# A change to a kernel

A Trainium2 kernel in raw Bass. Each change is traced through the code before it is run; then its result is given, and at the end why.

## The inputs

The reference program's inputs, by name, type and shape:

~~~text
x: float32 [3125, 256]
src: int32 [50000]
dst: int32 [50000]
L0_gnn_W: float32 [256, 256]
L0_gnn_bias: float32 [256]
L0_gnn_gamma: float32 [256]
L0_gnn_beta: float32 [256]
L0_ffn_router_w1: float32 [256, 128]
L0_ffn_router_b1: float32 [128]
L0_ffn_router_w2: float32 [128, 6]
L0_ffn_router_b2: float32 [6]
L0_ffn_expert_w1: float32 [6, 256, 256]
L0_ffn_expert_b1: float32 [6, 256]
L0_ffn_expert_w2: float32 [6, 256, 256]
L0_ffn_expert_b2: float32 [6, 256]
L0_ffn_expert_w3: float32 [6, 256, 256]
L0_ffn_expert_b3: float32 [6, 256]
~~~

## The kernel

This version passes the check below. Parts that the changes do not touch are left out, as marked.

~~~python
import concourse.bass as bass
from concourse import mybir
from contextlib import ExitStack
fp32 = mybir.dt.float32
fp16 = mybir.dt.float16
f32r = mybir.dt.float32r
i32 = mybir.dt.int32
ALU = mybir.AluOpType
ACT = mybir.ActivationFunctionType
AX = mybir.AxisListType
N, D, E = 3125, 256, 50000
P = 128
NT = -(-N // P)
FULL = N // P
LAST = N - FULL * P
DH = D // P
EP, EC = 125, 400
WIN = 16
KCH = 3
CAP = KCH * P
CNT = NT * WIN
GW = 32
GN = GW * WIN
NG = N // GN
# ... lines 25 to 33 stand in the diff
def build(nc, x, src, dst, W, bias, gamma, beta, rw1, rb1, rw2, rb2, w1, b1, w2, b2, w3, b3, out):
    ctx, ctx1, ctx2 = ExitStack(), ExitStack(), ExitStack()
    with ctx:
        def sb(name, shape, dt, scope=ctx):
            return scope.enter_context(nc.sbuf_tensor(name, shape, dt))
        def ps(name, shape, scope=ctx, dt=fp32):
            return scope.enter_context(nc.psum_tensor(name, shape, dt))
# ... lines 41 to 60 stand in the diff
        wgcn = sb("wgcn", [P, DH, D], fp32, ctx1)
        biasT = sb("biasT", [P, DH], fp32, ctx1)
        iota_i = sb("iota_i", [P, GN], i32, ctx1)
        iota_h = sb("iota_h", [P, CNT], fp16, ctx1)
# ... lines 65 to 73 stand in the diff
        dsti = sb("dsti", [EP, EC], i32, ctx1)
        nexti = sb("nexti", [EP, EC], i32, ctx1)
        ti = sb("ti", [EP, 4, EC], i32, ctx1)
        dstlo = sb("dstlo", [EP, EC], fp32, ctx1)
        dsthi = sb("dsthi", [EP, EC], fp32, ctx1)
        pack = sb("pack", [EP, EC, 2], fp32, ctx1)
        padk = sb("padk", [P, 6], fp32, ctx1)
        desc = sb("desc", [EP, EC], fp32, ctx1)
        descs = sb("descs", [EP, 1], fp32, ctx1)
        mv = sb("mv", [P, NT, 2], fp32, ctx1)
        st6 = sb("st6", [P, NT, 6], fp32, ctx1)
        rstd = sb("rstd", [P, NT], fp32, ctx1)
# ... lines 86 to 95 stand in the diff
        dinvz = sb("dinvz", [P, NT], fp32, ctx1)
        dstf = sb("dstf", [EP, EC], fp32, ctx1)
        goff_i = sb("goff_i", [P, NG + 1], i32, ctx1)
        gkey = sb("gkey", [EP, 1], fp32, ctx1)
        gidx = sb("gidx", [EP, 1], i32, ctx1)
        diag4 = C[:, 1, :, :].rearrange("p a b -> p (a b)").bitcast(fp32)[:, 0:(NG + 1) * GN].rearrange("p (g n) -> p g n", n=GN)
# ... lines 102 to 125 stand in the diff
        s_stat = sem("stats_ready")
        g_zero, g_xst, g_xsd = sem("gen_z_zeroed"), sem("gen_xs_staged"), sem("gen_xs_in_dram")
        g_row, g_oh, g_mm, g_add, g_y, g_u, g_idx, g_idx2 = (sem("gen_rows_gathered"), sem("gen_onehot_ready"), sem("gen_product_done"),
                                              sem("gen_z_added"), sem("gen_y_done"), sem("gen_u_ready"), sem("gen_index_ready"), sem("gen_key_ready"))
        g_turn = sem("gen_turn")
        windows = NG * GW + TAILW
        def parity(g):
            return g % 2 if isinstance(g, int) else bass.ds(g % 2, 1)
        def agg_at(g, m, cols):
            return agg[:, bass.ds(GN * g + m * NPAD, cols)]
# ... lines 136 to 143 stand in the diff
            sp.dma_start(wgcn[:], W.rearrange("(k p) n -> p k n", p=P)).then_inc(s_wt, 16)
            with nc.allow_non_contiguous_dma(reason="bias, one value per partition"):
                sp.dma_start(biasT[:], bias.rearrange("(k p) -> p k", p=P)).then_inc(s_wt, 16)
# ... lines 147 to 167 stand in the diff
            sp.wait_ge(s_oh, GW * (NG - 1) + BK)
            load_keys(GW * NG, TAILW, 0)
        @block.gpsimd
# ... lines 171 to 182 stand in the diff
            gp.wait_ge(s_flag, 1)
            general = gp.value_load(flag[0:1, 0:1], min_val=0, max_val=2 * E)
            with gp.If(general > 0):
                gp.wait_ge(g_xst, 1)
                gp.dma_start(xs_d.rearrange("(t p) d -> p t d", p=P), gen_xs[:, :].rearrange("p (t d) -> p t d", t=NT)).then_inc(g_xsd, 16)
                gp.wait_ge(g_xsd, 16)
                with gp.Fori(0, NG + 1) as g:
                    with gp.Fori(0, EC) as c:
                        gp.wait_ge(g_add, (EC + 1) * g + c + 1)
                        nc.gpsimd.tensor_copy(gidx[:], srci[:, bass.ds(c, 1)]).then_inc(g_idx, 1)
                        gp.wait_ge(g_idx, EC * g + c + 1)
                        gp.sem_inc(g_turn, 1)
                        gp.indirect_dma_start(out=gen_rows, out_offset=None, in_=xs_d[:, :],
                                              in_offset=bass.IndirectOffsetOnAxis(ap=gidx[:, 0:1], axis=0)).then_inc(g_row, 16)
        @block.scalar
        def _(act):
            act.dma_start(xx[:, 0:FULL, :], x[0:FULL * P, :].rearrange("(t p) d -> p t d", p=P)).then_inc(s_x, 16)
            act.wait_ge(s_cst, 2)
# ... lines 201 to 206 stand in the diff
                act.wait_ge(s_dbmm, g + 1)
                cols = GN if g < NG else P
                nc.scalar.activation(dinvb[:, GN * g:GN * g + cols], psZ[g % 2][:, 0:cols], ACT.Copy).then_inc(s_dinvb, 1)
            def evict_z(g, h, cols):
                act.wait_ge(s_z, 2 * g + h + 1)
                nc.scalar.activation(zbuf[:, h, 0:cols], psZ[h][:, 0:cols], ACT.Copy).then_inc(s_zev, 1)
            def add_bias(g, cols):
                for m in range(DH):
                    act.wait_ge(s_yev, 2 * g + m + 1)
                    at = agg_at(g, m, cols)
                    nc.scalar.activation(at, ubuf[:, m, 0:cols], ACT.Identity, bias=biasT[:, m:m + 1]).then_inc(s_agg, 1)
            def step(g, wins, sums, lagged, cols, zcols=GN):
                for w in range(wins):
                    act.wait_ge(s_cnt, GW * g + w + 1)
                    nc.scalar.activation(C[:, parity(g), :, WIN * w:WIN * w + WIN],
                                         psC[w % 4][:, 0:CNT].rearrange("p (s n) -> p s n", s=NT), ACT.Copy).then_inc(s_cev, 1)
                    if isinstance(g, int) and g == 0 and w < NT:
                        if w == 0:
# ... lines 225 to 242 stand in the diff
            step(1, GW, True, False, GN)
            act.wait_ge(s_xs, NT)
            act.wait_ge(s_xn, NT)
            with act.Fori(2, NG) as g:
                step(g, GW, True, True, GN)
            step(NG, TAILW, True, True, GN)
            step(NG + 1, 0, True, True, GN, TAILN)
            add_bias(NG, TAILN)
        @block.vector
        def _(dve):
            chain = [0]
            def link(ins):
                chain[0] += 1
                ins.then_inc(s_dve, 1)
                dve.wait_ge(s_dve, chain[0])
            nc.vector.memset(eps1[:], EPS)
            nc.vector.memset(ones[:], 1.0)
            nc.vector.memset(padk[:], -float(CNT * (windows + 1)))
            nc.vector.memset(xx[:, FULL, :], 0.0).then_inc(s_cst, 1)
            dve.wait_ge(s_cst, 2)
            nc.vector.tensor_copy(iota_h[:], iota_i[:, 0:CNT])
            nc.vector.tensor_copy(win_off[:], win_i[:])
            nc.vector.tensor_scalar(ident16[:], diff_i[:], 0.0, None, ALU.is_equal)
# ... lines 266 to 272 stand in the diff
            link(nc.vector.tensor_scalar(ti[:, 3, :], srci[:], P - 1, None, ALU.bitwise_and))
# ... lines 274 to 289 stand in the diff
            link(last)
# ... lines 291 to 319 stand in the diff
            link(nc.vector.tensor_scalar(dinvs[:], dinv[:], XSCALE, None, ALU.mult))
            for g in range(NG + 1):
                k = 4 if g < NG else 1
                ins = nc.vector.tensor_tensor(diag4[:, g, 0:k * P].rearrange("p (k n) -> p k n", k=k),
                                              identf[:].unsqueeze(1).to_broadcast([P, k, P]),
                                              dinvz[:, 4 * g:4 * g + k].unsqueeze(2).to_broadcast([P, k, P]), ALU.mult)
# ... lines 326 to 328 left out
            dve.wait_ge(s_flagmm, 1)
            nc.vector.tensor_copy(flag[:], psY[0][0:1, 16:17]).then_inc(s_flag, 1)
            def neighbour_u(g, cols):
                for m in range(DH):
                    dve.wait_ge(s_y, 2 * g + m + 1)
                    nc.vector.tensor_tensor(ubuf[:, m, 0:cols], psY[m][:, 0:cols], dinvb[:, bass.ds(GN * g, cols)],
                                            ALU.mult).then_inc(s_yev, 1)
            def norm_stats(g, cols):
                for m in range(DH):
                    dve.wait_ge(s_agg, 2 * g + m + 1)
                    nc.vector.bn_stats(stats[:, m, bass.ds(g, 1), :].rearrange("p a b -> p (a b)"), agg_at(g, m, cols)).then_inc(s_stat, 1)
            def step(g, wins, lagged):
                for w in range(wins):
                    at, slot = GW * g + w, w // BK
                    if w % BK == 0:
                        n = min(BK, wins)
                        dve.wait_ge(s_ek[slot], 16 * BK * g + 16 * n)
                        if not (isinstance(g, int) and g == 0):
                            dve.wait_ge(s_oh, GW * (g - 1) + BK * (slot + 1))
# ... lines 348 to 354 stand in the diff
                    for k in range(KCH):
                        nc.vector.tensor_scalar(oh_src[:, r, k, :], iota_h[:, 0:P], ekeys[:, slot, w % BK, k, 0:1], None, ALU.is_equal)
                        last = nc.vector.tensor_scalar(oh_key[:, r, k, :], iota_h[:], wkeys[:, slot, w % BK, k:k + 1], None, ALU.is_equal)
                    last.then_inc(s_oh, 1)
                    if isinstance(g, int) and g == 0 and 4 <= w < NT + 4:
                        t = w - 4
# ... lines 361 to 367 stand in the diff
                if lagged and wins < GW:
                    neighbour_u(g - 2, GN)
                    norm_stats(g - 2, GN)
            step(0, GW, False)
            step(1, GW, False)
            with dve.Fori(2, NG) as g:
                step(g, GW, True)
            step(NG, TAILW, True)
            step(NG + 1, 0, True)
            neighbour_u(NG, TAILN)
            norm_stats(NG, N - NG * GN)
            general = dve.value_load(flag[0:1, 0:1], min_val=0, max_val=2 * E)
            with dve.If(general > 0):
                dve.wait_ge(s_stat, 2 * (NG + 1))
                nc.vector.tensor_tensor(gen_xs[:, :], xs[:, 0, :, :].rearrange("p t d -> p (t d)"),
                                        xs[:, 1, :, :].rearrange("p t d -> p (t d)"), ALU.add).then_inc(g_xst, 1)
                def gen_group(g, cols, valid):
                    base = (EC + 1) * g
                    dve.wait_ge(g_mm, base + 1)
                    nc.vector.tensor_copy(zbuf[:, 0, 0:cols], psZ[0][:, 0:cols])
                    nc.vector.tensor_copy(zbuf[:, 1, 0:cols], psZ[1][:, 0:cols]).then_inc(g_add, 1)
                    with dve.Fori(0, EC) as c:
                        dve.wait_ge(g_add, base + c + 1)
                        nc.vector.tensor_tensor(gkey[:], dstf[:, bass.ds(c, 1)], goff_i[0:EP, bass.ds(g, 1)], ALU.add).then_inc(g_idx2, 1)
                        dve.wait_ge(g_idx2, EC * g + c + 1)
                        nc.vector.tensor_scalar(gen_oh[:, 0:cols], iota_i[0:EP, 0:cols], gkey[:, 0:1], None, ALU.is_equal).then_inc(g_oh, 1)
# ... lines 394 to 400 stand in the diff
                        dve.wait_ge(g_u, 4 * g + 2 * m + 1)
                        nc.vector.tensor_scalar(at, at, biasT[:, m:m + 1], None, ALU.add).then_inc(g_u, 1)
                        dve.wait_ge(g_u, 4 * g + 2 * m + 2)
                        nc.vector.bn_stats(stats[:, m, bass.ds(g, 1), :].rearrange("p a b -> p (a b)"), agg_at(g, m, valid))
                with dve.Fori(0, NG) as g:
                    gen_group(g, GN, GN)
# ... lines 407 to 428 stand in the diff
                if g >= 2:
                    pe.wait_ge(s_dinvb, g - 1)
                nc.tensor.matmul(psZ[g % 2][:, 0:cols], ones[:], diag4[:, g, 0:cols], start=True, stop=True).then_inc(s_dbmm, 1)
            pe.wait_ge(s_dinvb, NG + 1)
            def sum_parts(g, h, cols, tiles):
                parts = [(p, s) for p in range(2) for s in range(NT)]
                for i, (p, s) in enumerate(parts):
                    yield dict(out=psZ[h][:, 0:cols], lhsT=xs[:, p, s, P * h:P * h + P], rhs=C[:, parity(g), s, 0:cols],
                               start=(i == 0), stop=False)
                for j in range(tiles):
                    n = min(P, cols - P * j)
                    for p in range(2):
                        t = bass.ds(4 * g + j, 1)
# ... lines 442 to 453 stand in the diff
                    if m is None:
                        return
                    final = m["stop"]
# ... lines 457 to 463 stand in the diff
                for w in range(wins):
                    pe.wait_ge(s_oh, GW * g + w + 1)
                    if not (isinstance(g, int) and g == 0 and w < 4):
                        pe.wait_ge(s_cev, GW * g + w - 3)
                    for k in range(KCH):
# ... lines 469 to 500 stand in the diff
                    base = (EC + 1) * g
                    for h in range(DH):
                        for j in range(tiles):
                            n = min(P, cols - P * j)
                            for p in range(2):
                                t = bass.ds(4 * g + j, 1)
                                last = nc.tensor.matmul(psZ[h][:, P * j:P * j + n], xs[:, p, t, P * h:P * h + P].rearrange("p a b -> p (a b)"),
                                                        ident16[:, 0:n], start=(p == 0 and j == 0), stop=(j == tiles - 1 and p == 1))
                    last.then_inc(g_mm, 1)
                    with pe.Fori(0, EC) as c:
                        pe.wait_ge(g_row, 16 * (EC * g + c) + 16)
                        pe.wait_ge(g_oh, EC * g + c + 1)
                        for h in range(DH):
# ... lines 514 to 522 stand in the diff
                gen_group(NG, TAILN, 1)
        ctx1.close()
        fh = sb("fh", [P, DH, NPAD], f32r, ctx2)
        fl = sb("fl", [P, DH, NPAD], f32r, ctx2)
        wraw = sb("wraw", [P, 2, 3, DH, D], fp32, ctx2)
        wh = sb("wh", [P, 2, 3, DH, D], f32r, ctx2)
# ... lines 529 to 546 left out
        rank_i, rank = sb("rank_i", [P, NEXP], i32, ctx2), sb("rank", [P, NEXP], fp32, ctx2)
# ... lines 548 to 550 left out
        t_w, t_raw = sem("small_weights_loaded"), [sem(f"raw_weights_loaded{i}") for i in range(2)]
        t_act, t_pe, t_gp = sem("act_turn"), sem("pe_turn"), sem("pool_turn")
        t_dve = sem("dve_chain")
        t_bnv, t_bns, t_bn = sem("bn_var_ready"), sem("bn_std_ready"), sem("bn_ready")
        t_relu, t_tr, t_x1 = sem("relu_ready"), sem("y_transposed"), sem("x1_ready")
        t_v2, t_s2, t_f, t_ft, t_fh, t_fl = (sem("ln_var_ready"), sem("ln_std_ready"), sem("f_ready"), sem("f_transposed"),
                                             sem("f_hi_ready"), sem("f_ready_T"))
        t_rw, t_rh, t_rhs, t_lg = sem("router_weights_split"), sem("router_hidden_done"), sem("router_hidden_ready"), sem("logits_done")
        t_sub, t_exp, t_dm, t_e2, t_gate = (sem("logits_shifted"), sem("exp_ready"), sem("gap_ready"), sem("gap_exp_ready"), sem("gates_ready"))
        t_split, t_wsplit, t_rank = sem("weights_hi_ready"), sem("weights_split"), sem("rank_ready")
        t_l, t_r, t_h = [sem(f"layer{i}_done") for i in (1, 2)], [sem(f"layer{i}_relu_ready") for i in (1, 2)], [sem(f"layer{i}_parts_ready") for i in (1, 2)]
        t_l3, t_comb = sem("layer3_done"), sem("outputs_combined")
        t_gt, t_gts, t_b3, t_fin, t_out = sem("gates_transposed"), sem("gates_T_ready"), sem("b3_done"), sem("output_ready"), sem("output_stored")
        UNITS = NG + 1
# ... lines 565 to 568 left out
        def rows_of(t):
            return P if t < FULL else TAILN
# ... lines 571 to 573 left out
        def relu_unit(what, e, q, X, layer):
            unit_slot[0] = X
            what(e, 2 * q + X, layer, GN)
        def tail_unit(what, e, layer):
            what(e, NG, layer, TAILN)
        def gate_t(t, r):
            return gate[0:r, :, t]
        def three(into, pairs):
            last = None
            terms = [(a[i], b[j]) for a, b in pairs for i, j in ((0, 0), (0, 1), (1, 0))]
            for n, (a, b) in enumerate(terms):
                last = nc.tensor.matmul(into, a, b, start=(n == 0), stop=(n == len(terms) - 1))
            return last
        block2 = ctx2.enter_context(nc.Block())
        @block2.sync
        def _(sp):
# ... lines 590 to 598 left out
            sp.dma_start(rb2b[:], rb2.rearrange("(o n) -> o n", o=1).to_broadcast([P, NEXP])).then_inc(t_w, 16)
            sp.dma_start(b3s[:], b3).then_inc(t_w, 16)
            def load_expert(e, slot):
                for i, w in enumerate((w1, w2, w3)):
                    sp.dma_start(wraw[:, slot, i, :, :], w[bass.ds(e, 1), :, :].rearrange("e (k p) n -> p (e k) n", p=P)).then_inc(t_raw[slot], 16)
            load_expert(0, 0)
            load_expert(1, 1)
            with sp.Fori(1, NEXP // 2) as pair:
                for slot in range(2):
                    sp.wait_ge(t_wsplit, 2 * pair + slot - 1)
                    sp.sem_inc(s_turn, 1)
                    load_expert(2 * pair + slot, slot)
            for g in range(UNITS):
                sp.wait_ge(t_fin, 4 * g + tiles_of(g))
                if g < NG:
                    sp.dma_start(out[GN * g:GN * (g + 1), :].rearrange("(t p) d -> p t d", p=P), xx[:, 4 * g:4 * g + 4, :]).then_inc(t_out, 16)
                else:
                    sp.dma_start(out[FULL * P:N, :], xx[0:LAST, FULL, :]).then_inc(t_out, 16)
            sp.wait_ge(t_out, 16 * UNITS)
        @block2.gpsimd
        def _(gp):
            nc.gpsimd.iota(rank_i[:], pattern=[[-1, NEXP]], base=NEXP, channel_multiplier=0).then_inc(t_rank, 1)
# ... lines 621 to 639 left out
        def _(act):
# ... lines 641 to 643 left out
            for g in range(UNITS):
                cols = GN if g < NG else TAILN
                for m in range(DH):
                    at = agg[:, m * NPAD + GN * g:m * NPAD + GN * g + cols]
# ... lines 648 to 666 left out
            def relu_parts(e, g, layer, cols):
                u, X = UNITS * e + g, 0 if cols < GN else slot_of(g)
# ... lines 669 to 687 left out
        def _(dve):
            chain = [0]
            def link(ins):
                chain[0] += 1
                ins.then_inc(t_dve, 1)
                dve.wait_ge(t_dve, chain[0])
            for m in range(DH):
                last = nc.vector.bn_aggr(mvb[:, m, :], stats[:, m, :, :].rearrange("p a b -> p (a b)"))
# ... lines 696 to 712 left out
            for t in range(NT):
                last = nc.vector.bn_aggr(mv2[:, t, :], st6b[:, t, :])
# ... lines 715 to 717 left out
            for g in range(UNITS + 1):
                if g < UNITS:
                    if g >= 2:
                        dve.wait_ge(t_ft, g - 1)
                    for j in range(tiles_of(g)):
                        t = 4 * g + j
                        last = nc.vector.tensor_scalar(ftok[:, t % 8, :], xx[:, t, :], mv2[:, t, 0:1], rstd2[:, t:t + 1], ALU.subtract, ALU.mult)
                    last.then_inc(t_f, 1)
                if g >= 1:
                    cols = GN if g - 1 < NG else TAILN
                    for m in range(DH):
                        at = slice(GN * (g - 1), GN * (g - 1) + cols)
# ... lines 730 to 766 left out
            def low_part(e, g, layer, cols):
                u, X = UNITS * e + g, 0 if cols < GN else slot_of(g)
# ... lines 769 to 772 left out
            def combine(e, t, b, ahead, rows=P):
                v = NT * e + t
                dve.wait_ge(t_l3, v + ahead + 1)
                at = xx[0:rows, bass.ds(t, 1), :].rearrange("p a b -> p (a b)")
# ... lines 777 to 797 left out
        def _(pe):
            for t in range(NT):
# ... lines 800 to 804 left out
                for m in range(DH):
                    last = nc.tensor.transpose(bank[2 * (g % 2) + (t % 4) // 2][0:r, D * (t % 2) + P * m:D * (t % 2) + P * m + P],
# ... lines 807 to 809 left out
            for g in range(UNITS + 2):
                if g < UNITS:
# ... lines 812 to 814 left out
                    for m in range(DH):
                        for j in range(tiles_of(g)):
                            t = 4 * g + j
                            r = rows_of(t)
                            last = nc.tensor.transpose(bank[4 + 2 * (g % 2) + m][:, P * j:P * j + r], ftok[0:r, t % 8, P * m:P * m + P], identf[0:r, 0:r])
                    last.then_inc(t_ft, 1)
                if 1 <= g <= UNITS:
                    k_, cols = g - 1, GN if g - 1 < NG else TAILN
                    at = slice(GN * k_, GN * k_ + cols)
# ... lines 824 to 829 left out
                if g >= 2:
                    k_ = g - 2
                    pe.wait_ge(t_rhs, k_ + 1)
                    for j in range(tiles_of(k_)):
                        t = 4 * k_ + j
                        r = rows_of(t)
                        last = nc.tensor.matmul(bank[2][0:r, 8 * t:8 * t + NEXP], rhb[:, k_ % 2, P * j:P * j + r], rw2s[:], start=True, stop=True)
                    last.then_inc(t_lg, 1)
            pe.wait_ge(t_sub, 1)
            def layer_unit(e, g, layer, cols):
                X = 0 if cols < GN else slot_of(g)
# ... lines 841 to 874 left out
            for g in range(UNITS):
# ... lines 876 to 878 left out
                for j in range(n):
                    t = 4 * g + j
                    r = rows_of(t)
                    last = nc.tensor.transpose(bank[g % 2][0:NEXP, P * j:P * j + r], gate_t(t, r), identf[0:r, 0:r])
# ... lines 883 to 912 left out
~~~

## The check

Each version is built for the chip and then run in the instruction-level simulator with its race detector on. The run must end, and the outputs must be finite and agree with the reference within bounds. A version can fail by a data race, a semaphore race, a deadlock, NaN or inf, wrong values, a read of memory that it has not written, or a refusal by the build. The simulator fills memory that was never written with NaN and refuses most reads of bytes that still belong to an earlier tile.

## Change 1, to the kernel above

~~~diff
--- before.py
+++ after.py
@@ -25,9 +25,12 @@
 TAILW = -(-(N - NG * GN) // WIN)
 TAILN = TAILW * WIN
 NPAD = NG * GN + TAILN
-BK = 16
+BK = 8
+NS = GW // BK
 OHR = 4
-HR = 16
+HR = 20
+HLO = 64
+HHI = NT * P // HLO
 NEXP, H, RH = 6, 256, 128
 EPS = 1e-5
 XSCALE = 256.0
@@ -41,20 +44,20 @@
         def sem(name):
             return ctx.enter_context(nc.semaphore(name))
         keys_d = nc.dram_tensor("keys_d", [(E + CAP) * 2], fp32, kind="Internal").ap()
-        starts_d = nc.dram_tensor("starts_d", [NT * 8], i32, kind="Internal").ap()
         xs_d = nc.dram_tensor("xs_d", [NT * P, D], fp32, kind="Internal").ap()
         xx = sb("xx", [P, NT, D], fp32)
         agg = sb("agg", [P, NT * D], fp32)
         xn = agg[:, :].rearrange("p (t d) -> p t d", t=NT)
         stats = sb("stats", [P, DH, NG + 1, 6], fp32)
         identf = sb("identf", [P, P], fp32)
+        nmr = sb("nmr", [P, NT], fp32)
         eps1 = sb("eps1", [P, 1], fp32)
         C = sb("C", [P, 2, NT, GN], fp16, ctx1)
         xs = sb("xs", [P, 2, NT, D], fp16, ctx1)
         oh_src = sb("oh_src", [P, OHR, KCH, P], fp16, ctx1)
         oh_key = sb("oh_key", [P, OHR, KCH, CNT], fp16, ctx1)
-        ekeys = sb("ekeys", [P, 2, BK, KCH, 2], fp32, ctx1)
-        wkeys = sb("wkeys", [P, 2, BK, KCH], fp32, ctx1)
+        ekeys = sb("ekeys", [P, NS, BK, KCH, 2], fp32, ctx1)
+        wkeys = sb("wkeys", [P, NS, BK, KCH], fp32, ctx1)
         dinvb = sb("dinvb", [P, NT * P], fp32, ctx1)
         zbuf = sb("zbuf", [P, DH, GN], fp32, ctx1)
         ubuf = sb("ubuf", [P, DH, GN], fp32, ctx1)
@@ -65,9 +68,9 @@
         win_i = sb("win_i", [P, NG * GW + TAILW], i32, ctx1)
         win_off = sb("win_off", [P, NG * GW + TAILW], fp32, ctx1)
         diff_i = sb("diff_i", [P, P], i32, ctx1)
-        mask_i = sb("mask_i", [P, 9], i32, ctx1)
+        mask_i = sb("mask_i", [P, 8], i32, ctx1)
         ident16 = sb("ident16", [P, P], fp16, ctx1)
-        below = sb("below", [P, 9], fp32, ctx1)
+        below = sb("below", [P, 8], fp32, ctx1)
         upper = sb("upper", [NT, NT], fp32, ctx1)
         ones = sb("ones", [P, P], fp32, ctx1)
         srci = sb("srci", [EP, EC], i32, ctx1)
@@ -86,10 +89,10 @@
         deg = sb("deg", [P, NT], fp32, ctx1)
         dinv = sb("dinv", [P, NT], fp32, ctx1)
         dinvs = sb("dinvs", [P, NT], fp32, ctx1)
-        cum = sb("cum", [NT, 9], fp32, ctx1)
-        over = sb("over", [NT, 8], fp32, ctx1)
-        overs = sb("overs", [NT, 1], fp32, ctx1)
-        starti = sb("starti", [NT, 8], i32, ctx1)
+        total = sb("total", [NT, 1], fp32, ctx1)
+        rowf = sb("rowf", [1, NT * 8], fp32, ctx1)
+        over = sb("over", [1, NT * 8 - 1], fp32, ctx1)
+        overs = sb("overs", [1, 1], fp32, ctx1)
         row = sb("row", [1, NT * 8], i32, ctx1)
         flag = sb("flag", [1, 1], i32, ctx1)
         degr = sb("degr", [P, NT], fp32, ctx1)
@@ -102,24 +105,25 @@
         gen_oh = C[0:EP, 0, :, :].rearrange("p a b -> p (a b)").bitcast(fp32)[:, 0:GN]
         gen_xs = C[:, 1, :, :].rearrange("p a b -> p (a b)").bitcast(fp32)
         gen_rows = ubuf[0:EP, 0, 0:D]
-        hist_lo = C[0:EP, 0, 0:4, :].rearrange("p a b -> p (a b)").rearrange("p (r n) -> p r n", n=P)
-        hist_hi = C[0:EP, 1, :, :].rearrange("p a b -> p (a b)")[:, 0:EC * NT].rearrange("p (c n) -> p c n", n=NT)
+        hist = C[0:EP, 0, :, :].rearrange("p a b -> p (a b)")
+        hist_lo = hist[:, 0:2 * HR * HLO].rearrange("p (s r n) -> p s r n", s=2, n=HLO)
+        hist_hi = hist[:, 2 * HR * HLO:2 * HR * (HLO + HHI)].rearrange("p (s r n) -> p s r n", s=2, n=HHI)
         psC = [ps(f"psC{i}", [P, 512], ctx1) for i in range(4)]
         psZ = [ps(f"psZ{i}", [P, 512], ctx1) for i in range(2)]
         psY = [ps(f"psY{i}", [P, 512], ctx1) for i in range(2)]
-        s_edge, s_x, s_wt, s_cst = sem("edges_loaded"), sem("x_loaded"), sem("weights_loaded"), sem("constants_ready")
+        s_dst, s_edge, s_x, s_wt, s_cst = sem("dst_loaded"), sem("edges_loaded"), sem("x_loaded"), sem("weights_loaded"), sem("constants_ready")
         s_dve = sem("dve_step")
         s_packed, s_keys = sem("keys_packed"), sem("keys_in_dram")
         s_hoh, s_hmm = sem("degree_onehots_ready"), sem("degree_chunks_done")
         s_deg, s_cum, s_pref, s_flagmm = sem("deg_ready"), sem("cum_done"), sem("prefix_done"), sem("flag_done")
-        s_cumsb, s_start, s_sd, s_row = sem("cum_in_sbuf"), sem("starts_ready"), sem("starts_in_dram"), sem("row_loaded")
+        s_cumsb, s_row, s_over = sem("totals_in_sbuf"), sem("window_starts_ready"), sem("full_windows_counted")
         s_flag = sem("flag_ready")
         s_var, s_std, s_rstd, s_xn, s_sqd = sem("var_ready"), sem("std_ready"), sem("rstd_ready"), sem("xn_ready"), sem("sqrt_deg_ready")
         s_pool = sem("pool_step")
         s_dinv, s_xhi, s_xs = sem("dinv_ready"), sem("xs_hi_ready"), sem("xs_ready")
         s_diag, s_dbmm, s_dinvb = sem("diag_ready"), sem("dinv_row_done"), sem("dinv_row_ready")
         s_turn = sem("key_loads_turn")
-        s_ek = [sem(f"edge_keys_loaded{i}") for i in range(2)]
+        s_ek = [sem(f"edge_keys_loaded{i}") for i in range(NS)]
         s_wk = sem("window_keys_ready")
         s_oh, s_cnt, s_cev = sem("onehots_ready"), sem("counts_done"), sem("counts_evicted")
         s_z, s_zev, s_y, s_yev, s_agg = sem("z_done"), sem("z_evicted"), sem("y_done"), sem("y_evicted"), sem("agg_ready")
@@ -136,8 +140,8 @@
         block = ctx1.enter_context(nc.Block())
         @block.sync
         def _(sp):
+            sp.dma_start(dsti[:], dst.rearrange("(p c) -> p c", p=EP)).then_inc(s_dst, 16)
             sp.dma_start(srci[:], src.rearrange("(p c) -> p c", p=EP)).then_inc(s_edge, 16)
-            sp.dma_start(dsti[:], dst.rearrange("(p c) -> p c", p=EP)).then_inc(s_edge, 16)
             sp.dma_start(nexti[0:EP - 1, :], dst[1:1 + (EP - 1) * EC].rearrange("(p c) -> p c", p=EP - 1)).then_inc(s_edge, 16)
             sp.dma_start(nexti[EP - 1:EP, 0:EC - 1], dst[1 + (EP - 1) * EC:E].rearrange("(p c) -> p c", p=1)).then_inc(s_edge, 16)
             sp.dma_start(nexti[EP - 1:EP, EC - 1:EC], dst[E - 1:E].rearrange("(p c) -> p c", p=1)).then_inc(s_edge, 16)
@@ -147,21 +151,17 @@
             sp.wait_ge(s_packed, 2)
             sp.dma_start(keys_d[0:2 * E].rearrange("(p c) -> p c", p=EP), pack[:].rearrange("p c k -> p (c k)")).then_inc(s_keys, 16)
             sp.dma_start(keys_d[2 * E:2 * (E + CAP)].rearrange("(p c) -> p c", p=P), padk[:]).then_inc(s_keys, 16)
-            sp.wait_ge(s_start, 1)
-            sp.dma_start(starts_d.rearrange("(p c) -> p c", p=NT), starti[:]).then_inc(s_sd, 16)
-            sp.wait_ge(s_sd, 16)
-            sp.dma_start(row[:], starts_d.rearrange("(p c) -> p c", p=1)).then_inc(s_row, 16)
             sp.wait_ge(s_keys, 32)
-            sp.wait_ge(s_row, 16)
+            sp.wait_ge(s_row, 1)
             def load_keys(first, count, slot):
                 with sp.Fori(0, count) as w:
                     at = sp.value_load(row[0:1, bass.ds(first + w, 1)], min_val=0, max_val=E)
                     sp.dma_start(ekeys[:, slot, bass.ds(w, 1), :, :].rearrange("p w k c -> p (w k c)"),
                                  keys_d[bass.ds(2 * at, 2 * CAP)].rearrange("(p c) -> p c", p=P)).then_inc(s_ek[slot], 16)
-            load_keys(0, BK, 0)
-            load_keys(BK, BK, 1)
+            for slot in range(NS):
+                load_keys(BK * slot, BK, slot)
             with sp.Fori(1, NG) as g:
-                for slot in range(2):
+                for slot in range(NS):
                     sp.wait_ge(s_oh, GW * (g - 1) + BK * (slot + 1))
                     sp.sem_inc(s_turn, 1)
                     load_keys(GW * g + BK * slot, BK, slot)
@@ -171,12 +171,9 @@
         def _(gp):
             nc.gpsimd.iota(iota_i[:], pattern=[[1, GN]], base=0, channel_multiplier=0)
             nc.gpsimd.iota(diff_i[:], pattern=[[1, P]], base=0, channel_multiplier=-1)
-            nc.gpsimd.iota(mask_i[:], pattern=[[WIN, 9]], base=0, channel_multiplier=-1)
+            nc.gpsimd.iota(mask_i[:], pattern=[[WIN, 8]], base=0, channel_multiplier=-1)
             nc.gpsimd.iota(goff_i[:], pattern=[[-GN, NG + 1]], base=0, channel_multiplier=0)
             nc.gpsimd.iota(win_i[:], pattern=[[CNT, windows]], base=0, channel_multiplier=0).then_inc(s_cst, 1)
-            gp.wait_ge(s_rstd, 1)
-            for t in range(NT):
-                nc.gpsimd.tensor_scalar(xn[:, t, :], xx[:, t, :], mv[:, t, 0:1], rstd[:, t:t + 1], ALU.subtract, ALU.mult).then_inc(s_pool, 1)
             for t in range(NT):
                 gp.wait_ge(s_pool, t + 1)
                 nc.gpsimd.tensor_tensor(xx[:, t, :], xx[:, t, :], xn[:, t, :], ALU.add).then_inc(s_xn, 1)
@@ -201,6 +198,9 @@
             act.dma_start(xx[0:LAST, FULL, :], x[FULL * P:N, :]).then_inc(s_x, 16)
             act.wait_ge(s_var, 1)
             nc.scalar.activation(rstd[:], mv[:, :, 1], ACT.Sqrt, bias=eps1[:]).then_inc(s_std, 1)
+            act.wait_ge(s_rstd, 1)
+            for t in range(NT):
+                nc.scalar.activation(xn[:, t, :], xx[:, t, :], ACT.Identity, bias=nmr[:, t:t + 1], scale=rstd[:, t:t + 1]).then_inc(s_pool, 1)
             act.wait_ge(s_deg, 1)
             nc.scalar.activation(dinv[:], deg[:], ACT.Sqrt).then_inc(s_sqd, 1)
             for g in range(NG + 1):
@@ -225,18 +225,17 @@
                             act.wait_ge(s_dinv, 1)
                             act.wait_ge(s_pool, NT)
                         nc.scalar.activation(xs[:, 0, w, :], xn[:, w, :], ACT.Copy, scale=dinvs[:, w:w + 1]).then_inc(s_xhi, 1)
-                    if w == 8 and lagged:
+                    if w == 12 and lagged:
                         add_bias(g - 2, GN)
                     if sums and w == 17:
                         if lagged:
                             act.wait_ge(s_y, 2 * (g - 1))
                         evict_z(g - 1, 0, zcols)
-                    if sums and w == 29:
-                        evict_z(g - 1, 1, zcols)
+                    if lagged and w == 1:
+                        evict_z(g - 2, 1, GN)
                 if wins < GW:
-                    if lagged:
-                        add_bias(g - 2, GN)
-                        act.wait_ge(s_y, 2 * (g - 1))
+                    add_bias(g - 2, GN)
+                    act.wait_ge(s_y, 2 * (g - 1))
                     evict_z(g - 1, 0, zcols)
                     evict_z(g - 1, 1, zcols)
             step(0, GW, False, False, GN)
@@ -266,7 +265,12 @@
             nc.vector.tensor_scalar(identf[:], diff_i[:], 0.0, None, ALU.is_equal)
             nc.vector.tensor_scalar(below[:], mask_i[:], 0.0, None, ALU.is_gt)
             nc.vector.tensor_scalar(upper[:], diff_i[0:NT, 0:NT], 0.0, None, ALU.is_gt)
-            dve.wait_ge(s_edge, 80)
+            dve.wait_ge(s_dst, 16)
+            nc.vector.tensor_scalar(ti[:, 0, :], dsti[:], HLO - 1, None, ALU.bitwise_and)
+            link(nc.vector.tensor_scalar(ti[:, 1, :], dsti[:], 6, None, ALU.logical_shift_right))
+            nc.vector.tensor_copy(dstlo[:], ti[:, 0, :])
+            link(nc.vector.tensor_copy(dsthi[:], ti[:, 1, :]))
+            dve.wait_ge(s_edge, 64)
             nc.vector.tensor_scalar(ti[:, 0, :], srci[:], 7, 4, ALU.logical_shift_right, ALU.logical_shift_left)
             nc.vector.tensor_scalar(ti[:, 1, :], dsti[:], 4, None, ALU.logical_shift_right)
             nc.vector.tensor_scalar(ti[:, 2, :], dsti[:], WIN - 1, None, ALU.bitwise_and)
@@ -274,16 +278,6 @@
             nc.vector.tensor_copy(pack[:, :, 0], ti[:, 3, :]).then_inc(s_packed, 1)
             link(nc.vector.scalar_tensor_tensor(dstf[:], ti[:, 1, :], float(CNT), ti[:, 0, :], ALU.mult, ALU.add))
             nc.vector.tensor_tensor(pack[:, :, 1], dstf[:], ti[:, 2, :], ALU.add).then_inc(s_packed, 1)
-            dve.wait_ge(s_packed, 2)
-            nc.vector.tensor_scalar(ti[:, 0, :], dsti[:], P - 1, None, ALU.bitwise_and)
-            nc.vector.tensor_copy(dstf[:], dsti[:])
-            link(nc.vector.tensor_scalar(ti[:, 1, :], dsti[:], 7, None, ALU.logical_shift_right))
-            nc.vector.tensor_copy(dstlo[:], ti[:, 0, :])
-            nc.vector.tensor_tensor(desc[:], dsti[:], nexti[:], ALU.is_gt)
-            link(nc.vector.tensor_copy(dsthi[:], ti[:, 1, :]))
-            link(nc.vector.reduce_sum(descs[:], desc[:], AX.X))
-            link(nc.vector.tensor_tensor(hist_hi, iota_h[0:EP, 0:NT].unsqueeze(1).to_broadcast([EP, EC, NT]),
-                                    dsthi[:].unsqueeze(2).to_broadcast([EP, EC, NT]), ALU.is_equal))
             dve.wait_ge(s_x, 32)
             for t in range(NT):
                 last = nc.vector.bn_stats(st6[:, t, :], xx[:, t, :])
@@ -291,29 +285,38 @@
             for t in range(NT):
                 last = nc.vector.bn_aggr(mv[:, t, :], st6[:, t, :])
             last.then_inc(s_var, 1)
+            def degree(i, slot, first):
+                if not first:
+                    dve.wait_ge(s_hmm, 2 * i + slot - 1)
+                at = bass.ds(2 * HR * i + HR * slot, HR)
+                nc.vector.tensor_tensor(hist_lo[:, slot], iota_h[0:EP, 0:HLO].unsqueeze(1).to_broadcast([EP, HR, HLO]),
+                                        dstlo[:, at].unsqueeze(2).to_broadcast([EP, HR, HLO]), ALU.is_equal)
+                nc.vector.tensor_tensor(hist_hi[:, slot], iota_h[0:EP, 0:HHI].unsqueeze(1).to_broadcast([EP, HR, HHI]),
+                                        dsthi[:, at].unsqueeze(2).to_broadcast([EP, HR, HHI]), ALU.is_equal).then_inc(s_hoh, 1)
+            degree(0, 0, True)
+            degree(0, 1, True)
             dve.wait_ge(s_std, 1)
-            nc.vector.reciprocal(rstd[:], rstd[:]).then_inc(s_rstd, 1)
-            def degree(i, first):
-                for r in range(HR):
-                    if not first:
-                        dve.wait_ge(s_hmm, HR * (i - 1) + r + 1)
-                    at = HR * i + r
-                    nc.vector.tensor_scalar(hist_lo[:, r, :], iota_h[0:EP, 0:P], dstlo[:, bass.ds(at, 1)], None,
-                                            ALU.is_equal).then_inc(s_hoh, 1)
-            degree(0, True)
-            with dve.Fori(1, EC // HR) as i:
-                degree(i, False)
-            dve.wait_ge(s_hmm, EC)
-            link(nc.vector.tensor_copy(degr[:], psC[0][:, 0:NT]))
+            link(nc.vector.reciprocal(rstd[:], rstd[:]))
+            nc.vector.scalar_tensor_tensor(nmr[:], mv[:, :, 0], -1.0, rstd[:], ALU.mult, ALU.mult).then_inc(s_rstd, 1)
+            with dve.Fori(1, EC // HR // 2) as i:
+                degree(i, 0, False)
+                degree(i, 1, False)
+            dve.wait_ge(s_hmm, EC // HR)
+            counts = psC[0][0:HLO, 0:HHI].rearrange("p (t k) -> p k t", k=2)
+            nc.vector.tensor_copy(degr[0:HLO, :], counts[:, 0, :])
+            link(nc.vector.tensor_copy(degr[HLO:P, :], counts[:, 1, :]))
             nc.vector.tensor_scalar(deg[:], degr[:], 1.0, 1.0, ALU.add, ALU.max).then_inc(s_deg, 1)
             dve.wait_ge(s_cum, 1)
-            link(nc.vector.tensor_copy(cum[:], psY[0][0:NT, 0:9]))
-            nc.vector.tensor_tensor(over[:], cum[:, 1:9], cum[:, 0:8], ALU.subtract).then_inc(s_cumsb, 1)
+            nc.vector.tensor_copy(total[:], psY[0][0:NT, 0:1]).then_inc(s_cumsb, 1)
             dve.wait_ge(s_pref, 1)
-            nc.vector.tensor_scalar(starti[:], cum[:, 0:8], psY[1][0:NT, 0:1], None, ALU.add).then_inc(s_start, 1)
-            dve.wait_ge(s_cumsb, 1)
+            nc.vector.tensor_copy(row[:], psY[1][0:1, 0:NT * 8]).then_inc(s_row, 1)
+            link(nc.vector.tensor_copy(rowf[:], psY[1][0:1, 0:NT * 8]))
+            link(nc.vector.tensor_tensor(over[:], rowf[:, 1:NT * 8], rowf[:, 0:NT * 8 - 1], ALU.subtract))
             link(nc.vector.tensor_scalar(over[:], over[:], float(CAP), None, ALU.is_gt))
-            nc.vector.reduce_sum(overs[:], over[:], AX.X).then_inc(s_cumsb, 1)
+            nc.vector.reduce_sum(overs[:], over[:], AX.X)
+            link(nc.vector.tensor_tensor(desc[:], dsti[:], nexti[:], ALU.is_gt))
+            nc.vector.reduce_sum(descs[:], desc[:], AX.X).then_inc(s_over, 1)
+            nc.vector.tensor_copy(dstf[:], dsti[:])
             dve.wait_ge(s_sqd, 1)
             link(nc.vector.reciprocal(dinv[:], dinv[:]))
             nc.vector.tensor_scalar(dinvz[:], dinv[:], 1.0 / XSCALE, None, ALU.mult)
@@ -348,7 +351,7 @@
                         nc.vector.tensor_tensor(wkeys[:, slot, 0:n, :], ekeys[:, slot, 0:n, :, 1],
                                                 win_off[:, bass.ds(at, n)].unsqueeze(2).to_broadcast([P, n, KCH]),
                                                 ALU.subtract).then_inc(s_wk, 1)
-                        dve.wait_ge(s_wk, 2 * g + slot + 1)
+                        dve.wait_ge(s_wk, NS * g + slot + 1)
                     if not (isinstance(g, int) and g == 0 and w < OHR):
                         dve.wait_ge(s_cnt, at - OHR + 1)
                     r = w % OHR
@@ -361,7 +364,7 @@
                         dve.wait_ge(s_xhi, t + 1)
                         nc.vector.scalar_tensor_tensor(xs[:, 1, t, :], xn[:, t, :], dinvs[:, t:t + 1], xs[:, 0, t, :],
                                                        ALU.mult, ALU.subtract).then_inc(s_xs, 1)
-                    if lagged and w == 4:
+                    if lagged and w == 8:
                         neighbour_u(g - 2, GN)
                     if lagged and w == 16:
                         norm_stats(g - 2, GN)
@@ -394,7 +397,7 @@
                         dve.wait_ge(g_mm, base + c + 2)
                         nc.vector.tensor_tensor(zbuf[:, 0, 0:cols], zbuf[:, 0, 0:cols], psZ[0][:, 0:cols], ALU.add)
                         nc.vector.tensor_tensor(zbuf[:, 1, 0:cols], zbuf[:, 1, 0:cols], psZ[1][:, 0:cols], ALU.add).then_inc(g_add, 1)
-                    dve.wait_ge(g_y, g + 1)
+                    dve.wait_ge(g_y, 2 * g + 2)
                     for m in range(DH):
                         at = agg_at(g, m, cols)
                         nc.vector.tensor_tensor(at, psY[m][:, 0:cols], dinvb[:, bass.ds(GN * g, cols)], ALU.mult).then_inc(g_u, 1)
@@ -407,22 +410,31 @@
                 gen_group(NG, TAILN, N - NG * GN)
         @block.tensor
         def _(pe):
-            def degree(i, first, final):
+            def degree(i, slot, first, final):
+                pe.wait_ge(s_hoh, 2 * i + slot + 1)
                 for r in range(HR):
-                    pe.wait_ge(s_hoh, HR * i + r + 1)
-                    nc.tensor.matmul(psC[0][:, 0:NT], hist_lo[:, r, :], hist_hi[:, bass.ds(HR * i + r, 1), :].rearrange("p a b -> p (a b)"),
-                                     start=(first and r == 0), stop=(final and r == HR - 1)).then_inc(s_hmm, 1)
-            degree(0, True, False)
-            with pe.Fori(1, EC // HR - 1) as i:
-                degree(i, False, False)
-            degree(EC // HR - 1, False, True)
+                    last = nc.tensor.matmul(psC[0][0:HLO, 0:HHI], hist_lo[:, slot, r, :], hist_hi[:, slot, r, :],
+                                            start=(first and r == 0), stop=(final and r == HR - 1))
+                last.then_inc(s_hmm, 1)
+            degree(0, 0, True, False)
+            degree(0, 1, False, False)
+            with pe.Fori(1, EC // HR // 2 - 1) as i:
+                degree(i, 0, False, False)
+                degree(i, 1, False, False)
+            degree(EC // HR // 2 - 1, 0, False, False)
+            degree(EC // HR // 2 - 1, 1, False, True)
             pe.wait_ge(s_deg, 1)
-            nc.tensor.matmul(psY[0][0:NT, 0:9], degr[:], below[:], start=True, stop=True).then_inc(s_cum, 1)
+            nc.tensor.matmul(psY[0][0:NT, 0:1], degr[:], ones[:, 0:1], start=True, stop=True).then_inc(s_cum, 1)
+            starts = psY[1][0:1, 0:NT * 8].rearrange("p (t j) -> p j t", j=8)
+            for j in range(8):
+                nc.tensor.matmul(starts[:, j, :], below[:, j:j + 1], degr[:], start=(j == 0), stop=False)
             pe.wait_ge(s_cumsb, 1)
-            nc.tensor.matmul(psY[1][0:NT, 0:1], upper[:], cum[:, 8:9], start=True, stop=True).then_inc(s_pref, 1)
-            pe.wait_ge(s_cumsb, 2)
+            for j in range(8):
+                last = nc.tensor.matmul(starts[:, j, :], total[:], upper[:], start=False, stop=(j == 7))
+            last.then_inc(s_pref, 1)
+            pe.wait_ge(s_over, 1)
             nc.tensor.matmul(psY[0][0:1, 16:17], descs[:], ones[0:EP, 0:1], start=True, stop=False)
-            nc.tensor.matmul(psY[0][0:1, 16:17], overs[:], ones[0:NT, 0:1], start=False, stop=True).then_inc(s_flagmm, 1)
+            nc.tensor.matmul(psY[0][0:1, 16:17], overs[:], ones[0:1, 0:1], start=False, stop=True).then_inc(s_flagmm, 1)
             for g in range(NG + 1):
                 cols = GN if g < NG else P
                 pe.wait_ge(s_diag, g + 1)
@@ -442,12 +454,12 @@
                         yield dict(out=psZ[h][:, P * j:P * j + n],
                                    lhsT=xs[:, p, t, P * h:P * h + P].rearrange("p a b -> p (a b)") if not isinstance(g, int) else xs[:, p, 4 * g + j, P * h:P * h + P],
                                    rhs=ident16[:, 0:n], start=False, stop=(j == tiles - 1 and p == 1))
-            def products(g, cols):
+            def products(g, cols, done=s_y):
                 for m in range(DH):
                     for k in range(DH):
                         last = nc.tensor.matmul(psY[m][:, 0:cols], wgcn[:, k, P * m:P * m + P], zbuf[:, k, 0:cols],
                                                 start=(k == 0), stop=(k == DH - 1))
-                    yield last
+                    last.then_inc(done, 1)
             def run(todo, n):
                 for _ in range(n):
                     m = next(todo, None)
@@ -457,7 +469,7 @@
                     ins = nc.tensor.matmul(m["out"], m["lhsT"], m["rhs"], start=m["start"], stop=m["stop"])
                     if final:
                         ins.then_inc(s_z, 1)
-            def step(g, wins, sums, lagged, cols=GN, tiles=4):
+            def step(g, wins, sums, lagged, third=True, cols=GN, tiles=4):
                 todo = [iter(())] * 2
                 if sums:
                     todo = [sum_parts(g - 1, h, cols, tiles) for h in range(DH)]
@@ -469,32 +481,39 @@
                         last = nc.tensor.matmul(psC[w % 4][:, 0:CNT], oh_src[:, w % OHR, k, :], oh_key[:, w % OHR, k, :],
                                                 start=(k == 0), stop=(k == KCH - 1))
                     last.then_inc(s_cnt, 1)
-                    if wins == GW and sums:
-                        if w == 1:
-                            pe.wait_ge(s_cev, GW * g)
-                            if not lagged:
-                                pe.wait_ge(s_xs, NT)
-                        if 1 <= w < 15:
-                            run(todo[0], 5)
-                        elif 15 <= w < 29:
-                            run(todo[1], 5)
-                if sums and wins < GW:
-                    pe.wait_ge(s_cev, min(GW * g, NG * GW + TAILW) if wins else NG * GW + TAILW)
-                for h in range(DH):
-                    run(todo[h], 1000)
-                if sums:
+                    if sums and w == 1:
+                        pe.wait_ge(s_cev, GW * g)
+                        pe.wait_ge(s_zev, 2 * g - 3) if lagged else pe.wait_ge(s_xs, NT)
+                    if sums and 1 <= w < 16:
+                        run(todo[0], 4)
+                    if lagged and w == 3:
+                        pe.wait_ge(s_zev, 2 * (g - 1))
+                        if third:
+                            pe.wait_ge(s_yev, 2 * (g - 2))
+                        products(g - 2, GN)
+                    if sums and w >= 16:
+                        run(todo[1], 4)
+                if 0 < wins < GW:
+                    run(todo[0], 1000)
+                    run(todo[1], 1000)
+                if wins == 0:
+                    pe.wait_ge(s_zev, 2 * (g - 1))
+                    pe.wait_ge(s_yev, 2 * (g - 2))
+                    products(g - 2, GN)
+                    pe.wait_ge(s_cev, NG * GW + TAILW)
+                    run(todo[0], 1000)
+                    run(todo[1], 1000)
                     pe.wait_ge(s_zev, 2 * g)
-                    if lagged:
-                        pe.wait_ge(s_yev, 2 * (g - 1))
-                    for last in products(g - 1, cols):
-                        last.then_inc(s_y, 1)
+                    pe.wait_ge(s_yev, 2 * (g - 1))
+                    products(g - 1, cols)
             pe.wait_ge(s_wt, 32)
             step(0, GW, False, False)
             step(1, GW, True, False)
-            with pe.Fori(2, NG) as g:
+            step(2, GW, True, True, False)
+            with pe.Fori(3, NG) as g:
                 step(g, GW, True, True)
             step(NG, TAILW, True, True)
-            step(NG + 1, 0, True, True, TAILN, 1)
+            step(NG + 1, 0, True, True, True, TAILN, 1)
             general = pe.value_load(flag[0:1, 0:1], min_val=0, max_val=2 * E)
             with pe.If(general > 0):
                 def gen_group(g, cols, tiles):
@@ -514,9 +533,7 @@
                             last = nc.tensor.matmul(psZ[h][:, 0:cols], gen_rows[:, P * h:P * h + P], gen_oh[:, 0:cols], start=True, stop=True)
                         last.then_inc(g_mm, 1)
                     pe.wait_ge(g_add, base + EC + 1)
-                    for last in products(g, cols):
-                        pass
-                    last.then_inc(g_y, 1)
+                    products(g, cols, g_y)
                 pe.wait_ge(g_xst, 1)
                 with pe.Fori(0, NG) as g:
                     gen_group(g, GN, 4)
~~~

### Trace

1. The hunks, in order.
   - Constants: BK 16→8, NS=4, HR=20, HLO=64, HHI=50.
   - `starts_d` goes; `nmr` is added; `ekeys`/`wkeys` become 4 slots of 8; `mask_i`/`below` become 8 wide.
   - `cum`/`starti` become `total`/`rowf`; `over` is [1,199]; the histogram lives in C[:,0].
   - Semaphores: `s_dst`, `s_over`, four `s_ek`.
   - SP: dst loads first, `row` no longer comes by DMA, four key slots.
   - Pool: the xn loop goes. ACT gains it; bias and z eviction move.
   - DVE: degree in batches of 20, new starts, `s_wk` by NS, u at w==8, `g_y` 2g+2.
   - PE: batched degree in psC[0], starts in psY[1], products at w==3 of the next step, step 2 peeled.

2. Space. ctx tensors take 52,152 bytes (xx and agg 25,600 each, stats 336, identf 512, nmr 100, eps1 4). The ctx1 tensors sum to about 144,200 with rowf 800 and over 796. The total of about 196,400 is under the roughly 208 KiB usable that the Trainium skill's SBUF page gives. Phase two grows by only 100 bytes.

3. Edge loads. `s_dst` gets one DMA and its wait is 16. `s_edge` gets srci and three nexti pieces, 64, matching `dve.wait_ge(s_edge, 64)`. dsthi's `link` waits before ti[:,0] and ti[:,1] are rewritten, and link values are read only after a wait. `desc` needs nexti, covered by 64. dstf's first values are read by pack before the later `tensor_copy(dstf[:], dsti[:])`, with many links between.

4. Degree handshake. With b=2i+slot, DVE waits `s_hmm >= b-1` before refilling the slot of batch b-2; that batch's increment is number b-1. For b=2 the wait is 1, for b=19 it is 18. PE waits `s_hoh >= b+1`. DVE runs i=0 and 1..9, PE runs 0, 1..8, 9: 20 batches each, and the DVE wait is EC//HR=20. The last slice is columns 380..399. Buffers: 2560+2000=4560 of 12800 fp16 elements. No overlap with diag4, which is in C[:,1].

5. Are the counts placed right? Output [lo,hi] counts node 64*hi+lo. `"p (t k) -> p k t"` gives hi=2t+k, so node = 128t+64k+lo; k=0 goes to degr[0:64], k=1 to degr[64:128]. PSUM partitions 0..63 are written to SBUF partitions 64..127; both start on a quadrant boundary. One link follows both copies before deg and PE read degr.

6. Starts. `below[p,j]` is 16j>p, `upper[t',t]` is t>t', so starts[j,t] = edges in tile t below 16j plus the totals of earlier tiles. Does one `start=(j == 0)` serve eight strided outputs? The skill's PSUM page says start clears the whole bank in the quadrant and a later matmul overwrites where the bit is clear. Columns 8t+j are disjoint, so j=1..7 overwrite first, then the second round adds. Nothing else writes psY[1] between. All 200 columns are written before DVE copies them after `s_pref`. Values up to 50,000 are exact in fp32.

7. Flag. over has 199 differences; the dropped window 199 covers nodes 3184..3199, past N. `overs`, then linked `desc`, then `descs` with `s_over`; PE waits 1. The psY[0] flag matmul follows `s_cumsb`, which DVE raises on its read of that bank. K=1 matches overs [1,1] and ones[0:1,0:1].

8. xn on ACT. `nmr` is -mean*rstd: rstd is linked, mv is ordered through `s_var`→ACT→`s_std`. ACT waits `s_rstd`, so bias and scale exist. Did Pool lose its ordering? It waits `s_pool >= t+1`, raised by the activation that wrote xn[t] and read xx[t], so both its read and its overwrite of xx are ordered. xx's load reaches ACT through DVE's `s_x` wait. The pad rows give 0*316+(-0)=0. ACT's next wait, `s_deg`, needs only DVE and PE, which do not need xn there. Closed.

9. Key slots. Slot s gets 128 increments per full group. DVE waits 128g+128; the next load of that slot waits `s_oh >= 32(g-1)+8(s+1)`, after DVE passed that wait, so only full counts are used. Tail: 6*128+64=832 and n=4 gives 832. `s_wk`: four per group, tail wait 25, reached. SP's row reads go to index 195 of 200, after `s_row`. keys_d end: 2(50000+384), the exact size.

10. Sums without the final flush in full steps. Each half has 50+8=58 matmuls. w=1..15 gives 60 calls, w=16..31 gives 64; both exhaust. So ACT's step g+1 write of C[parity(g-1)], behind `s_cnt` of its first window, follows all readers, since the skill's TensorE page says matmuls complete in program order.

11. PSUM psZ reuse. The `s_zev` order is now (0,0) at step 1 w17, (0,1) at step 2 w1, (1,0) at step 2 w17, and so on, still numbered 2g+h+1. PE at step 2 w1 waits 1, at step 5 waits 7: psZ[0] of g-2 is evicted. At w3 it waits 2(g-1), which covers psZ[1] before w16. At step 1 the older dinv rows are covered by `s_dinvb`=7.

12. zbuf and psY. products(g-2) waits zev 2(g-1), so both halves are present. ACT overwrites zbuf[0] at w17 after `s_y >= 2(g-1)`; zbuf[1] is overwritten at the next w1, after that same wait. psY needs neighbour_u(g-3): yev 2(g-2), which PE waits from step 3. Step 2 skips it with a zero count; the earlier flag and start reads preceded DVE's first `s_oh`.

13. ubuf and agg. neighbour_u at w8 overwrites ubuf read by add_bias(g-3); norm_stats(g-3) at the previous w16 waited both `s_agg`. The first agg write is at ACT step 2 w12, after `s_xs` and `s_xn` reach NT.

14. Is there a cycle in step g? PE w3 needs ACT w1, which needs PE window 1 and s_z 2(g-1), already raised in step g-1. DVE w8 needs products at PE w3. ACT w12 needs yev from DVE w8. DVE w16 needs agg from ACT w12, which needs count 13; DVE has emitted past that. ACT w17 needs s_z from PE w15. All point backwards.

15. Tail. Step 6: PE waits cev 192, zev 9, then zev 10 and yev 8 at w3; products(4) raises s_y to 10; both sums are flushed. ACT evicts (4,1) at w1, then add_bias(4), waits s_y 10, evicts to zev 12. Step 7: PE waits 12 and yev 10, products(5), cev 196, sums(6), then zev 14 and yev 12, products(6). ACT's add_bias(5), s_y 12 and evictions 13,14 fit; DVE does u(5), statistics(5), u(6). No wait exceeds its supply.

16. General branch. products raises `g_y` twice, DVE waits 2g+2, PE's next products wait on g_add, which DVE raises only after reading psY.

17. Weighing: no fault was met. The riskiest new accesses are the strided starts in psY[1], closed by `start=(j == 0)` on disjoint columns, and the delayed psZ/zbuf rotation, closed by `pe.wait_ge(s_zev, 2 * (g - 1))` with ACT's `s_y` wait. The remaining doubt is a builder rule on those strided groups, on which the Trainium skill does not say more. The forecast is a pass.

Verdict before the run: it passes the check (chance of passing: 86 in 100).

### Result

The version passed the check.

## Why change 1 passed

A near version failed with a data race:

~~~text
RaceCondition: Single-core race (core 0)
WRITE(zbuf) without proper synchronization with prior op READ(zbuf) which is PE instruction #1626, but this WRITE is only synchronized with PE instructions through #1618.
Prior Instruction I-3986 :  PE Matmult out=[dt.float32@psY1_set:[[512, 128], [1, 512]]] in=[dt.float32@zbuf_set+512:[[1024, 128], [1, 512]], dt.float32@wgcn_set+384:[[512, 128], [1, 128]]] start_tensor_calc=False stop_tensor_calc=True tile_size=(128, 128) tile_position=(0, 0)  update:S[y_done]++1
[cut]
~~~

From that version to this one:

~~~diff
--- before.py
+++ after.py
@@ -235,6 +235,4 @@
                         evict_z(g - 2, 1, GN)
                 if wins < GW:
-                    if wins:
-                        evict_z(g - 2, 1, GN)
                     add_bias(g - 2, GN)
                     act.wait_ge(s_y, 2 * (g - 1))
~~~

The fragile place is the z rotation: products for group g-2 now run in step g, and `s_zev` stands for which halves of `zbuf` are filled. In the tail, NG = 6 and TAILW = 4, so window 1 exists and `if lagged and w == 1:` already evicts (4,1), count 10. The tail block must then evict only (5,0) and (5,1), counts 11 and 12, after `act.wait_ge(s_y, 2 * (g - 1))`, which is 10 and means products(4) is done.

The near version evicted (4,1) again under `if wins:`, ahead of that wait. Its own wait, `s_z` at 10, was long met. ACT's latest PE wait there was window 3's `s_cnt`. PE then issues four sum matmuls and the four of products(4). The message shows the same distance, #1618 to #1626. Its read is `zbuf_set+512`, half 1, with `wgcn_set+384` (k = 1, m = 1) and `y_done`, the last product. The message does not name the write; the repeat is the likely one. The extra count would also have let PE's wait for 12 pass before (5,1) was evicted (not run).

The deciding rule comes from the message: a write must be synchronised with the earlier PE read. The code's `s_y` wait meets it.

The trace in hindsight. Steps 12 and 15 decided it. Step 12 ties each overwrite of `zbuf` to an `s_y` wait. Step 15 counts the tail: (4,1) at window 1 for 10, `s_y` 10, evictions to 12, then 13 and 14. Recounting agrees, as it does for 58 matmuls per half, `s_ek` 832, `s_wk` 25 and the 20 degree batches. The result settles, for the check, the doubt of step 17: the build accepts the strided starts in psY[1], and the simulator's values agree. Nothing there was run on a chip. Step 17 ranked the right rotation as risky, though step 15 did not ask whether a second eviction in the tail would break it.

To carry over. When an eviction moves into a numbered window of a later step, count the evictions in the short tail step too: each half must be written once, behind the wait for the products that last read it.
